# A change to a kernel

A Trainium2 kernel in raw Bass. Each change is traced through the code before it is run; then its result is given, and at the end why.

## The inputs

From the reference program:

~~~python
kernel_name = 'mk_recurrent_d2_jaxref_r8_05c400'
~~~

The reference program's inputs, by name, type and shape:

~~~text
L0_attn_X: float32 [4, 1024, 128]
L0_attn_W_qkv: float32 [128, 3072]
L0_attn_W_out: float32 [1024, 128]
L0_ffn_router_w: float32 [8, 128]
L0_ffn_w_fc: float32 [8, 512, 128]
L0_ffn_w_proj: float32 [8, 128, 512]
L0_ffn_shared_fc: float32 [512, 128]
L0_ffn_shared_proj: float32 [128, 512]
L1_attn_dt: float32 [64]
L1_attn_A: float32 [64]
L1_attn_Bmat: float32 [128, 64]
L1_attn_C: float32 [64, 128]
L1_attn_D: float32 [128]
L1_attn_norm_w: float32 [128]
L1_ffn_w_gate: float32 [352, 128]
L1_ffn_w_up: float32 [352, 128]
L1_ffn_w_down: float32 [128, 352]
~~~

## The kernel

This version passes the check below. Parts that the changes do not touch are left out, as marked.

~~~python
import concourse.bass as bass
from concourse import mybir
from contextlib import ExitStack
F32 = mybir.dt.float32
F32R = mybir.dt.float32r
U32 = mybir.dt.uint32
ALU = mybir.AluOpType
ACT = mybir.ActivationFunctionType
AX = mybir.AxisListType
B, T, D = 4, 1024, 128
NT = B * T
P = 128
TILES = NT // P
TPB = T // P
CH = 512
NCH = NT // CH
H, DH = 16, 64
PAIRS = H // 2
# ... lines 19 to 25 stand in the diff
IB = [(0, 128), (128, 128), (256, 96)]
# ... lines 27 to 29 left out
def attention_early(nc, ctx, g):
    sb, pb, sem = g.scope(ctx)
    g.qkv = sb("qkv_raw", [P, PAIRS, 3, 2 * DH], F32)
    g.wout = sb("wout_raw", [P, PAIRS, D], F32)
    g.w_hi = sb("w_hi", [P, 2, 2 * DH], F32R)
    g.w_lo = sb("w_lo", [P, 2, 2 * DH], F32R)
    g.wv_hi = sb("wv_hi", [P, PAIRS, 2 * DH], F32R)
    g.wv_lo = sb("wv_lo", [P, PAIRS, 2 * DH], F32R)
    g.wo = [sb(f"wo{i}", [P, D], F32) for i in range(2)]
# ... lines 39 to 44 stand in the diff
    g.V = [sb(f"V{p}", [P, TPB, 2 * DH], F32) for p in range(2)]
    g.attn_w_in = sem("attn_w_in")
# ... lines 47 to 50 left out
def rest_of_w_qkv(nc, g, src):
    nc.gpsimd.tensor_tensor(g.w_lo[:, :, :].rearrange("p c d -> p (c d)"), src,
                            g.w_hi[:, :, :].rearrange("p c d -> p (c d)").bitcast(F32), ALU.subtract).then_inc(g.wlo_staged, 1)
def layer0_norm_and_router(nc, ctx, g):
    sb, pb, sem = g.scope(ctx)
    x_tok = g.x_tok[:, :].rearrange("p (n d) -> p n d", d=D)
# ... lines 57 to 74 left out
    before = sb("before", [P, P], F32)
    ones = sb("ln_ones", [P, P], F32)
# ... lines 77 to 83 stand in the diff
    fills = sb("fills", [P, E], F32)
    ends = sb("ends", [P, E], F32)
# ... lines 86 to 93 left out
    ps_lg = [pb(f"ps_lg{i}", [P, TPB * E]) for i in range(2)]
    ps_n = [pb(f"ps_n{i}", [P, TILES * E]) for i in range(2)]
    x_in = [sem(f"x_in{b}") for b in range(B)]
    consts_in = sem("consts_in")
    zeros_done = sem("zeros_done")
    zeroed = sem("zeroed")
    mh_done = sem("mh_done")
    stats_done = sem("stats_done")
    var_done = sem("var_done")
    rstd_done = sem("rstd_done")
    xn_done = sem("xn_done")
    xt_ready = sem("xt_ready")
    hi_done = sem("hi_done")
    lo_done = sem("lo_done")
# ... lines 108 to 117 left out
    def cols(b):
        return slice(b * T, (b + 1) * T)
    with nc.Block() as block:
        @block.sync
        def _(sp):
            for b in range(B):
                sp.dma_start(x_tok[:, tiles(b), :], g.inp["X"][b].rearrange("(n p) d -> p n d", p=P)).then_inc(x_in[b], 16)
                if b == 0:
                    for dst, src in ((g.ident, "ident_d"), (rw_raw, "router_wT"), (iota8, "iota8_d"), (before, "before_d"),
                                     (tile_no, "tile_no_d"), (row_no, "row_no_d")):
                        sp.dma_start(dst[:, :], g.inp[src]).then_inc(consts_in, 16)
                    sp.dma_start(carry[:, :, :], g.inp["carry_d"]).then_inc(consts_in, 16)
# ... lines 130 to 135 stand in the diff
                sp.dma_start(rows[k], zeros[:, :]).then_inc(zeroed, 16)
            sp.wait_ge(zeroed, 64)
        @block.gpsimd
        def _(pool):
            nc.gpsimd.memset(mhalf[:, :], -0.5).then_inc(mh_done, 1)
            pool.wait_ge(mh_done, 1)
            for b in range(B):
                pool.wait_ge(var_done, b + 1)
                nc.gpsimd.tensor_tensor(rstd[:, b, :], var_eps[:, b, :], mhalf[:, :], ALU.pow).then_inc(rstd_done, 1)
                if b == 0:
                    nc.gpsimd.memset(ones[:, :], 1.0).then_inc(mh_done, 1)
                    nc.gpsimd.memset(zeros[:, :], 0.0).then_inc(zeros_done, 1)
            pool.wait_ge(rstd_done, B)
            pool.wait_ge(mh_done, 2)
            pool.wait_ge(zeros_done, 1)
            nc.gpsimd.memset(g.ones_r[:, :].bitcast(F32), 1.0).then_inc(g.preset, 1)
            nc.gpsimd.memset(g.mxw[:, :, :], 0.0).then_inc(g.preset, 1)
            nc.gpsimd.memset(g.V[1][:, TPB - 2:TPB, :], 0.0).then_inc(g.preset, 1)
            nc.gpsimd.memset(g.probs[:, :, :, :], 0.0).then_inc(g.preset, 1)
# ... lines 155 to 157 left out
            pool.sem_inc(g.add_done, ADD0 - 1)
# ... lines 159 to 162 left out
        def _(act):
# ... lines 164 to 170 stand in the diff
            nc.scalar.activation(g.w_hi[:, :, :], g.qkv[:, 0, 0:2, :], ACT.Copy).then_inc(g.w_staged, 1)
            act.wait_ge(gap_done, B)
            nc.scalar.activation(ratio[:, :], gap[:, :], ACT.Exp).then_inc(ratio_done, 1)
        @block.vector
        def _(v):
# ... lines 176 to 198 left out
            def low(b):
                v.wait_ge(hi_done, b + 1)
                nc.vector.tensor_tensor(g.xl[:, cols(b)], ps_t[b % 2][:, :], g.xh[:, cols(b)].bitcast(F32), ALU.subtract).then_inc(lo_done, 1)
# ... lines 202 to 271 left out
        def _(pe):
# ... lines 273 to 300 left out
            pe.wait_ge(picks_done, B)
# ... lines 302 to 305 left out
def expert_tiles(nc, ctx, g, routed):
    sb, pb, sem = g.scope(ctx)
# ... lines 308 to 338 stand in the diff
    ps_o = [pb(f"{tag}ps_o{i}", [P, CH]) for i in range(NO)]
# ... lines 340 to 349 stand in the diff
    hi_done = sem(tag + "hi_done")
    lo_done = sem(tag + "lo_done")
    down_done = sem(tag + "down_done")
    o_done = sem(tag + "o_done")
    y_ready = sem(tag + "y_ready")
# ... lines 355 to 366 stand in the diff
        gate_done = sem("gate_done")
    def is_int(i, value):
        return isinstance(i, int) and i == value
# ... lines 370 to 378 stand in the diff
        return near(i, q, NB)
    def turns(eng, body):
        body(0)
        if LAST > 1:
# ... lines 383 to 402 stand in the diff
                pe.wait_ge(x_in[s], i * 16 + 16)
# ... lines 404 to 419 stand in the diff
                    xh, xl = x_hi[s % NX][:, :], x_lo[s % NX][:, :]
# ... lines 421 to 427 left out
                nc.tensor.matmul(z, wl[:, w], xh, start=False, stop=True).then_inc(z_ready, 1)
# ... lines 429 to 440 stand in the diff
                nc.tensor.matmul(o, wh[:, w], h_hi[:, q % NH, :], start=j == 0, stop=False)
                nc.tensor.matmul(o, wl[:, w], h_hi[:, q % NH, :], start=False, stop=False)
                nc.tensor.matmul(o, wh[:, w], h_lo[:, q % NH, :], start=False, stop=j == FT - 1).then_inc(down_done, 1)
            def token_rows(i, s):
                pe.wait_ge(o_done, NO + i * NS + s + 1)
                pe.wait_ge(y_done, i * NS + s + 1)
# ... lines 447 to 454 stand in the diff
                        tokens(*tile(i, s + 1))
                    if blk(i, q - LAG):
# ... lines 457 to 489 stand in the diff
            def relu(i, q):
                act.wait_ge(z_ready, i * NB + q + 1)
                act.wait_ge(sq_done, i * NB + q + 1)
                nc.scalar.activation(r[:, q % NZ, :], ps_z[q % NZ][:, :], ACT.Relu).then_inc(relu_done, 1)
            def high(i, q):
                act.wait_ge(sq_done, NZ + i * NB + q + 1)
                act.wait_ge(down_done, i * NB + q + 1)
                nc.scalar.activation(h_hi[:, q % NH, :], r2[:, q % NH, :], ACT.Copy).then_inc(hi_done, 1)
            def result(i, s):
                act.wait_ge(down_done, NH + (i * NS + s + 1) * FT)
                if routed:
                    act.wait_ge(y_ready, i * NS + s + 1)
                    dst = oT[s % NO][:, :]
# ... lines 503 to 650 stand in the diff
    KT = T // P
# ... lines 652 to 657 stand in the diff
    P0 = 2
    PRESETS = 6
    HEADS = [slice(x * DH, (x + 1) * DH) for x in range(2)]
    qkv, wout, w_hi, w_lo, wv_hi, wv_lo, wo = g.qkv, g.wout, g.w_hi, g.w_lo, g.wv_hi, g.wv_lo, g.wo
    probs, psum_k, mask, ones, ones_r, mxw, V = g.probs, g.psum_k, g.mask, g.ones, g.ones_r, g.mxw, g.V
    w_in, preset, w_staged, wlo_staged, add_done = g.attn_w_in, g.preset, g.w_staged, g.wlo_staged, g.add_done
# ... lines 664 to 670 left out
    raw = sb("attn_raw", [P, CH], F32)
# ... lines 672 to 678 stand in the diff
    ps_v = pb("ps_v", [P, CH])
    ps_x = pb("ps_x", [P, CH])
# ... lines 681 to 693 left out
    picked = sem("picked")
# ... lines 695 to 700 stand in the diff
    LIST = [name for names in VISIT for name in names]
    FIRST = ["K0", "Q0", "K1", "V0", "V1", "Q1", "V2", "max0", "V3"]
    FIRST_MAX = {"Q0": range(0, 4), "K1": range(4, KT)}
    LAST = ["out0", "den1", "out1"]
# ... lines 705 to 737 left out
    with nc.Block() as block:
        @block.sync
# ... lines 740 to 756 stand in the diff
                names = FIRST if n is None else LAST if n is N else LIST
# ... lines 758 to 908 left out
        def _(act):
# ... lines 910 to 914 left out
            def read(n, name, par):
# ... lines 916 to 918 left out
                if name[0] in "KQ":
                    nc.scalar.activation((k_hi if name[0] == "K" else q_hi)[par][:, chunk(name)], ps_x[:, :], ACT.Copy).then_inc(hi_done, 1)
                elif name[0] == "V":
                    two = int(name[1]) + (0 if n is None else 2 - 2 * par)
                    rows = V_next[:, two * 2:two * 2 + 2, :].rearrange("p t d -> p (t d)")
                    if n is not None and two == 0:
                        act.wait_ge(v_moved[1], n // 2 * 16 + 16)
# ... lines 926 to 931 stand in the diff
            act.wait_ge(preset, PRESETS)
            nc.scalar.activation(warm[:, :], ones[:, 0:1], ACT.Exp)
            act.sem_inc(p_done, P0)
            for name in FIRST:
                read(None, name, 0)
                if name == "V2":
                    nc.scalar.activation(w_hi[:, :, :], qkv[:, 1, 0:2, :], ACT.Copy).then_inc(w_staged, 1)
            for n, par in pairs(act):
                for t in range(STEPS):
# ... lines 941 to 953 left out
                    if p == VISITS // 2:
                        act.wait_ge(attn_done, n * 2 + 2)
                        keep_values(n * 2 + 2)
# ... lines 957 to 962 stand in the diff
        @block.gpsimd
        def _(pool):
# ... lines 965 to 981 stand in the diff
# ... lines 982 to 995 left out
        def _(v):
# ... lines 997 to 1005 left out
            def low(n, name, par):
                hi, lo = (k_hi, k_lo) if name[0] == "K" else (q_hi, q_lo)
                v.wait_ge(hi_done, rounded(n, name))
                nc.vector.tensor_tensor(lo[par][:, chunk(name)], ps_x[:, :], hi[par][:, chunk(name)].bitcast(F32), ALU.subtract).then_inc(xv_done, 1)
            def shifts(n, name):
                hf = int(name[3])
                v.wait_ge(x_ready, nth(n, name))
                nc.vector.tensor_tensor(shift[hf][:, :].rearrange("p (j q) -> p j q", j=4),
                                        ps_x[:, 0:P].unsqueeze(1).to_broadcast([P, 4, P]),
                                        mask[:, :].unsqueeze(2).to_broadcast([P, 4, P]), ALU.mult).then_inc(shift_done, 1)
                v.wait_ge(shift_done, 1 if n is None else n * 2 + (2 if hf else 3))
                v.sem_inc(xv_done, 1)
            def inverse(n, hf, part):
                cols = slice(part * P, (part + 1) * P)
                v.wait_ge(xa_done, reads(n, f"den{hf}"))
# ... lines 1021 to 1026 stand in the diff
                v.wait_ge(raw_done, k)
                nc.vector.tensor_tensor(attn[:, :], raw[:, :], rden[:, :], ALU.mult).then_inc(attn_done, 1)
            def add_out(n, name):
                pair = (n + N - 1) % N
# ... lines 1031 to 1037 stand in the diff
                if name[0] in "KQ":
                    low(None, name, 0)
# ... lines 1040 to 1045 left out
            for n, par in pairs(v):
# ... lines 1047 to 1069 left out
                step(9)
# ... lines 1071 to 1076 stand in the diff
                step(13)
# ... lines 1078 to 1114 left out
def layer1(nc, ctx, g):
    sb, pb, sem = g.scope(ctx)
# ... lines 1117 to 1121 left out
    LAST = NCH - 1
# ... lines 1123 to 1172 left out
    ps_x = ps_a[:, 0:CH]
# ... lines 1174 to 1177 left out
    x_in = [sem(f"x1_in{b}") for b in range(B)]
    c_in = sem("l1_consts_in")
    w_in = sem("l1_weights_in")
# ... lines 1181 to 1194 left out
    y_ready = sem("y_ready")
    y_done = sem("y_done")
# ... lines 1197 to 1217 left out
    o_done = sem("o_done")
    stored = sem("stored")
    def rows(b):
        return slice(b * TPB, (b + 1) * TPB)
    def blocks(ap):
        return ap.rearrange("p (n k) -> p n k", k=BLK)
# ... lines 1224 to 1233 left out
    def first(c):
# ... lines 1235 to 1248 left out
    with nc.Block() as block:
# ... lines 1250 to 1266 left out
        def _(pool):
# ... lines 1268 to 1314 left out
            def body(c):
                n = streams_before(c)
                if not first(c):
                    pool.wait_ge(hT_ready, c)
                for i, end in enumerate((A_END, 2 * QS if no_input(c) else B_END)):
                    pool.wait_ge(q_step, steps_before(c) + end)
                    scaled(hq[:, i * HT:(i + 1) * HT, :].rearrange("p t (n k) -> p (t n) k", k=BLK), q_h[i],
                           n + i).then_inc(hq_done, 1)
                    if i == 0 and not last(c):
                        hidden(c + 1, 0)
                        hidden(c + 1, 1)
                if not no_input(c):
                    quantised_input(c + 3, steps_before(c) + X_END, n + 2)
            chunks(body)(pool)
        @block.scalar
        def _(act):
# ... lines 1331 to 1334 left out
            def weights():
                act.wait_ge(wT_ready, 1)
                for k in range(2):
                    nc.scalar.activation(wT_gu[:, k * INNER:(k + 1) * INNER], ps_c[:, k * CH:k * CH + INNER], ACT.Copy)
                for j, (lo, n) in enumerate(IB):
                    ins = nc.scalar.activation(wT_dn[0:n, j, :], ps_d[0:n, j * P:(j + 1) * P], ACT.Copy)
                ins.then_inc(wT_done, 1)
# ... lines 1342 to 1364 left out
            def gate(c):
                act.wait_ge(dn_ready, c + 1)
                if not first(c):
                    act.wait_ge(pr2_done, c)
                nc.scalar.activation(g1[:, :], ps_x, ACT.Silu).then_inc(g1_done, 1)
# ... lines 1370 to 1395 left out
            def body(c):
                if not first(c):
                    gate(c - 1)
                if not no_hidden(c):
                    input_T(c + 2)
                if first(c):
                    recurrence(0)
                if not no_result(c):
                    finish(c - 2)
                act.wait_ge(hT_ready, c + 1)
                for j, (lo, n) in enumerate(IB):
                    ins = nc.scalar.activation(hqT[0:n, j, :], ps_h[j][0:n, :], ACT.Copy)
                ins.then_inc(hT_done, 1)
                if not no_hidden(c):
                    gate_up(c + 2)
                if first(c):
                    recurrence(1)
# ... lines 1413 to 1417 left out
        def _(v):
# ... lines 1419 to 1436 left out
            def moments(b):
# ... lines 1438 to 1442 left out
                gate = g.gate[:, b * T:(b + 1) * T]
# ... lines 1444 to 1488 left out
            def body(c):
                hA, hB = ((h[:, bass.ds(c % 2, 1), i * HT:(i + 1) * HT, :].rearrange("p a t (n k) -> p (a t n) k", k=BLK),
                           *(a[:] for a in q_h[i])) for i in range(2))
                v.wait_ge(h_done, c * TC + HT)
                if not first(c):
                    v.wait_ge(hq_done, 2 * c - 1)
                quantise(nc, v, q_step, steps_before(c), [hA])
                if not no_result(c):
                    gated(c - 2)
                v.wait_ge(h_done, c * TC + TC)
                if not first(c):
                    v.wait_ge(hq_done, 2 * c)
                if no_input(c):
                    quantise(nc, v, q_step, steps_before(c) + QS, [hB])
                else:
                    v.wait_ge(xq_done, c + 3)
                    quantise(nc, v, q_step, steps_before(c) + QS, [hB, (input_rows(c + 3), *(a[:] for a in q_x))])
                if first(c):
                    states_of(1)
# ... lines 1508 to 1520 left out
        def _(pe):
# ... lines 1522 to 1528 left out
            def weights():
                pe.wait_ge(wq_done, 2)
                pe.wait_ge(ud_done, 1)
                for k in range(2):
                    for j, (lo, n) in enumerate(IB):
                        nc.tensor.transpose(ps_c[:, k * CH + lo:k * CH + lo + n], wq_gu[0:n, 3 * k + j, :], g.ident[0:n, 0:n])
                for j, (lo, n) in enumerate(IB):
                    ins = nc.tensor.transpose(ps_d[0:n, j * P:(j + 1) * P], wq_dn[:, lo:lo + n], g.ident[:, :])
                ins.then_inc(wT_ready, 1)
            def state_inputs(b):
# ... lines 1539 to 1550 left out
                for k in range(HALF):
                    cols = slice(k * CH, (k + 1) * CH)
# ... lines 1553 to 1567 left out
            def token_rows(c):
                pe.wait_ge(pr2_done, c + 1)
                for t in range(TC):
                    o = ps_o[:, t * P:(t + 1) * P]
                    nc.tensor.matmul(o, pr2[:, t * P:(t + 1) * P], g.ident[:, :], start=True, stop=False)
                    ins = nc.tensor.matmul(o, g.ident[:, :], x1[:, bass.ds(c * TC + t, 1), :].rearrange("p a d -> p (a d)"), start=False, stop=True)
                ins.then_inc(o_ready, 1)
# ... lines 1575 to 1597 left out
            def body(c):
# ... lines 1599 to 1633 left out
        def sb(name, shape, dt):
            return ctx.enter_context(nc.sbuf_tensor(name, shape, dt))
        def pb(name, shape):
            return ctx.enter_context(nc.psum_tensor(name, shape, F32))
        def sem(name):
            return ctx.enter_context(nc.semaphore(name))
        return sb, pb, sem
def program(nc, args, out):
# ... lines 1642 to 1649 stand in the diff
        g.x_tok = sb("x_tok", [P, NT], F32)
        g.gate = g.x_tok
# ... lines 1652 to 1671 left out
def layouts(np, a):
    c = np.ascontiguousarray
    def both(fc, proj):
        n = fc.shape[0]
        up = fc.transpose(0, 2, 1)
        dn = proj.transpose(0, 2, 1).reshape(n, FT, P, D).transpose(0, 2, 1, 3).reshape(n, P, FF)
        return c(np.concatenate([up, dn], axis=2).reshape(n * P, 2 * FF))
    wq = a["L0_attn_W_qkv"].reshape(D, PAIRS, 2 * DH, 3)
    carry = np.ones((P, E, TILES), np.float32)
    carry[:, :, 0] = 0.0
    mask = np.zeros((2, DH, 4), np.float32)
    for j in range(4):
        mask[:, j, j] = -1.0
    return {
# ... lines 1686 to 1694 left out
        "shared_d": both(a["L0_ffn_shared_fc"][None], a["L0_ffn_shared_proj"][None]),
# ... lines 1696 to 1701 stand in the diff
        "C_d": c(np.concatenate([a["L1_attn_C"]] * 2)),
# ... lines 1703 to 1721 left out
~~~

## The check

Each version is built for the chip and then run in the instruction-level simulator with its race detector on. The run must end, and the outputs must be finite and agree with the reference within bounds. A version can fail by a data race, a semaphore race, a deadlock, NaN or inf, wrong values, a read of memory that it has not written, or a refusal by the build. The simulator fills memory that was never written with NaN and refuses most reads of bytes that still belong to an earlier tile.

## Change 1, to the kernel above

~~~diff
--- before.py
+++ after.py
@@ -19,7 +19,8 @@
 RING = 8
 ADD0 = 8
 E, FF = 8, 512
-ROUTED = -(-(2 * NT // CH + E - 1) // 4) * 4
+ROUTED = 2 * NT // CH + E - 1
+ROW = D + 1
 FT = FF // P
 S = 64
 INNER = 352
@@ -39,6 +40,7 @@
     g.probs = sb("probs", [P, RING, 2, CH], F32)
     g.psum_k = [sb(f"psum_k{h}", [P, 2, CH], F32) for h in range(2)]
     g.mask = sb("mask", [P, 4], F32)
+    g.place = sb("place", [P, 2, TILES], U32)
     g.ones = sb("ones", [P, DH], F32)
     g.ones_r = sb("ones_r", [P, P], F32R)
     g.mxw = sb("mxw", [P, 2, DH], F32)
@@ -77,7 +79,7 @@
     carry = sb("carry", [P, E, TILES], F32)
     tile_no = sb("tile_no", [P, ROUTED], F32)
     row_no = sb("row_no", [P, 1], F32)
-    zeros = sb("zeros", [P, ROUTED * CH * D // P // 4], F32)
+    zeros = sb("zeros", [P, ROUTED * CH * ROW // P // 4], F32)
     in_tile = sb("in_tile", [P, E, TILES], F32)
     up_to = sb("up_to", [P, E, TILES], F32)
     count = sb("count", [P, E], U32)
@@ -130,6 +132,7 @@
             sp.dma_start(g.qkv[:, :, :, :], g.inp["qkv_d"]).then_inc(g.attn_w_in, 16)
             sp.dma_start(g.wout[:, :, :], g.inp["wout_d"]).then_inc(g.attn_w_in, 16)
             sp.dma_start(g.mask[:, :], g.inp["mask_d"]).then_inc(g.attn_w_in, 16)
+            sp.dma_start(g.place[:, :, :], g.inp["place_d"]).then_inc(g.attn_w_in, 16)
             sp.wait_ge(zeros_done, 1)
             rows = g.rows[:, :].rearrange("(k p n) d -> k p (n d)", k=4, p=P)
             for k in range(4):
@@ -164,7 +167,7 @@
             for b in range(B):
                 act.wait_ge(xt_ready, b + 1)
                 nc.scalar.activation(g.xh[:, cols(b)], ps_t[b % 2][:, :], ACT.Copy).then_inc(hi_done, 1)
-            act.wait_ge(g.attn_w_in, 48)
+            act.wait_ge(g.attn_w_in, 64)
             nc.scalar.activation(g.wo[0][:, :], g.wout[:, 0, :], ACT.Copy)
             nc.scalar.activation(g.wo[1][:, :], g.wout[:, 1, :], ACT.Copy)
             nc.scalar.activation(g.wv_hi[:, :, :], g.qkv[:, :, 2, :], ACT.Copy)
@@ -308,31 +311,37 @@
     tag = "r_" if routed else "s_"
     NTI = ROUTED if routed else NCH
     NS = 4
-    NI = NTI // NS
+    NI = -(-NTI // NS)
     NB = NS * FT
     LAST = NI - 1
+    NTL = NTI - LAST * NS
+    NBL = NTL * FT
     LAG = 5
     SPLIT = 2
     NZ = 4
     NH = 8
     NO = 2
-    NW = 2 if routed else 1
+    NW = NS if routed else 1
     NX = 2
     r = sb(tag + "relu", [P, NZ, CH], F32)
     r2 = sb(tag + "relu2", [P, NH, CH], F32)
     h_hi = sb(tag + "h_hi", [P, NH, CH], F32R)
     h_lo = sb(tag + "h_lo", [P, NH, CH], F32R)
-    w_raw = [sb(f"{tag}w_raw{s}", [P, 2 * FF], F32) for s in range(NS if routed else 1)]
-    w_hi = [sb(f"{tag}w_hi{s}", [P, 2 * FF], F32R) for s in range(NW)]
-    w_lo = [sb(f"{tag}w_lo{s}", [P, 2 * FF], F32R) for s in range(NW)]
     if routed:
+        w = [sb(f"{tag}w{s}", [P, 4 * FF], F32R) for s in range(NS)]
+        w_hi = [t[:, 0:2 * FF] for t in w]
+        w_lo = [t[:, 2 * FF:4 * FF] for t in w]
         w_row = [sb(f"{tag}w_row{s}", [P, 1], U32) for s in range(NS)]
-        x_raw = [sb(f"{tag}x_raw{s}", [P, CH // P, D], F32) for s in range(NS)]
+        x_raw = [sb(f"{tag}x_raw{s}", [P, CH // P, ROW], F32) for s in range(NS)]
         x_hi = [sb(f"{tag}x_hi{s}", [P, CH], F32R) for s in range(NX)]
         x_lo = [sb(f"{tag}x_lo{s}", [P, CH], F32R) for s in range(NX)]
         oT = [sb(f"{tag}oT{s}", [P, CH], F32) for s in range(NO)]
         y_row = [sb(f"{tag}y_row{s}", [P, CH // P, D], F32) for s in range(NS)]
+        y_at = [sb(f"{tag}y_at{s}", [P, CH // P, 1], U32) for s in range(NS)]
     else:
+        w_raw = sb("s_w_raw", [P, 2 * FF], F32)
+        w_hi = [sb("s_w_hi", [P, 2 * FF], F32R)]
+        w_lo = [sb("s_w_lo", [P, 2 * FF], F32R)]
         oT_all = sb("s_oT", [P, NT], F32)
         y = [sb(f"y{k}", [P, TILES, D], F32) for k in range(2)]
     ps_z = [pb(f"{tag}ps_z{i}", [P, CH]) for i in range(NZ)]
@@ -340,10 +349,6 @@
     ps_2 = pb(tag + "ps_2", [P, 2 * CH])
     ps_x, ps_y = ps_2[:, 0:CH], ps_2[:, CH:2 * CH]
     w_in = [sem(f"{tag}w_in{s}") for s in range(NS if routed else 1)]
-    uphi_done = sem(tag + "uphi_done")
-    dnhi_done = sem(tag + "dnhi_done")
-    uplo_done = sem(tag + "uplo_done")
-    dnlo_done = sem(tag + "dnlo_done")
     z_ready = sem(tag + "z_ready")
     relu_done = sem(tag + "relu_done")
     sq_done = sem(tag + "sq_done")
@@ -355,12 +360,15 @@
     if routed:
         x_in = [sem(f"x_in{s}") for s in range(NS)]
         row_done = sem("row_done")
+        at_done = sem("at_done")
         xt_ready = sem("xt_ready")
         xhi_done = sem("xhi_done")
         xlo_done = sem("xlo_done")
         y_done = sem("y_done")
         y_out = [sem(f"y_out{s}") for s in range(NS)]
     else:
+        whi_done = sem("s_whi_done")
+        wlo_done = sem("s_wlo_done")
         y_in = [[sem(f"y_in{b}{k}") for k in range(2)] for b in range(B)]
         sum_step = sem("sum_step")
         sum_done = sem("sum_done")
@@ -370,9 +378,11 @@
     def near(i, k, n):
         if k < 0:
             return None if is_int(i, 0) else (i - 1, k + n)
-        if k >= n:
-            return None if is_int(i, LAST) else (i + 1, k - n)
-        return i, k
+        if is_int(i, LAST):
+            return (i, k) if k < n * NTL // NS else None
+        return (i, k) if k < n else (i + 1, k - n)
+    def blocks(i):
+        return range(NBL if is_int(i, LAST) else NB)
     def tile(i, s):
         return near(i, s, NS)
     def blk(i, q):
@@ -383,20 +393,33 @@
             with eng.Fori(1, LAST) as i:
                 body(i)
         body(LAST)
+    def batch_at(i, s):
+        t = i * NS + s
+        return t // 2 - 2 if t % 2 == 0 and t >= 4 else None
     with nc.Block() as block:
         @block.sync
         def _(sp):
             if not routed:
-                sp.dma_start(w_raw[0][:, :], g.inp["shared_d"]).then_inc(w_in[0], 16)
+                sp.dma_start(w_raw[:, :], g.inp["shared_d"]).then_inc(w_in[0], 16)
+                for b in range(B):
+                    for k in range(2):
+                        first = 1 + k * NT + b * T
+                        sp.dma_start(y[k][:, b * TPB:(b + 1) * TPB, :],
+                                     g.results[first:first + T, :].rearrange("(n p) d -> p n d", p=P)).then_inc(y_in[b][k], 16)
                 return
             def load(i, s):
                 sp.dma_start(x_raw[s][:, :, :], g.rows[bass.ds((i * NS + s) * CH, CH), :].rearrange("(n p) d -> p n d", p=P)).then_inc(x_in[s], 16)
+            def reload(i, s):
+                sp.wait_ge(xt_ready, (i - 1) * NS + s + 1)
+                sp.wait_ge(at_done, (i - 1) * NS + s + 1)
+                load(i, s)
             for s in range(NS):
                 load(0, s)
-            with sp.Fori(1, NI) as i:
+            with sp.Fori(1, LAST) as i:
                 for s in range(NS):
-                    sp.wait_ge(xt_ready, (i - 1) * NS + s + 1)
-                    load(i, s)
+                    reload(i, s)
+            for s in range(NTL):
+                reload(LAST, s)
         @block.tensor
         def _(pe):
             def tokens(i, s):
@@ -404,16 +427,16 @@
                 if not (is_int(i, 0) and s == 0):
                     pe.wait_ge(xlo_done, i * NS + s)
                 for t in range(CH // P):
-                    ins = nc.tensor.transpose(ps_x[:, t * P:(t + 1) * P], x_raw[s][:, t, :], g.ident[:, :])
+                    ins = nc.tensor.transpose(ps_x[:, t * P:(t + 1) * P], x_raw[s][:, t, 0:D], g.ident[:, :])
                 ins.then_inc(xt_ready, 1)
             def up(i, q):
                 s, j = divmod(q, FT)
                 if j == 0:
                     if routed:
                         pe.wait_ge(xlo_done, i * NS + s + 1)
-                        pe.wait_ge(uplo_done, i * NS + s + 1)
+                        pe.wait_ge(w_in[s], i * 16 + 16)
                     elif is_int(i, 0) and s == 0:
-                        pe.wait_ge(uplo_done, 1)
+                        pe.wait_ge(wlo_done, 1)
                 pe.wait_ge(relu_done, i * NB + q + 1)
                 w = slice(j * P, (j + 1) * P)
                 if routed:
@@ -429,12 +452,8 @@
             def down(i, q):
                 s, j = divmod(q, FT)
                 if j == 0:
-                    if routed:
-                        pe.wait_ge(dnlo_done, i * NS + s + 1)
-                    elif is_int(i, 0) and s == 0:
-                        pe.wait_ge(dnlo_done, 1)
                     pe.wait_ge(o_done, i * NS + s + 1)
-                pe.wait_ge(lo_done, NH + i * NB + q + 1)
+                pe.wait_ge(lo_done, i * NB + q + 1)
                 w = slice(FF + j * P, FF + (j + 1) * P)
                 wh, wl = w_hi[s % NW], w_lo[s % NW]
                 o = ps_o[s % NO][:, :]
@@ -447,8 +466,15 @@
                 for t in range(CH // P):
                     ins = nc.tensor.transpose(ps_y[:, t * P:(t + 1) * P], oT[s % NO][:, t * P:(t + 1) * P], g.ident[:, :])
                 ins.then_inc(y_ready, 1)
+            def shared_rows(b):
+                pe.wait_ge(o_done, NO + 2 * b + 2)
+                if b:
+                    pe.wait_ge(sum_step, b)
+                for t in range(TPB):
+                    ins = nc.tensor.transpose(ps_2[:, t * P:(t + 1) * P], oT_all[:, b * T + t * P:b * T + (t + 1) * P], g.ident[:, :])
+                ins.then_inc(y_ready, 1)
             def body(i):
-                for q in range(NB):
+                for q in blocks(i):
                     s, j = divmod(q, FT)
                     up(i, q)
                     if routed and j == 0 and tile(i, s + 1):
@@ -457,33 +483,23 @@
                         down(*blk(i, q - LAG))
                     if routed and j == 0 and tile(i, s - 3):
                         token_rows(*tile(i, s - 3))
+                    if not routed and j == 0 and batch_at(i, s) is not None:
+                        shared_rows(batch_at(i, s))
             pe.sem_inc(down_done, NH)
             pe.sem_inc(y_ready, NO)
             if routed:
                 tokens(0, 0)
             turns(pe, body)
-            for q in range(NB - LAG, NB):
+            for q in range(NBL - LAG, NBL):
                 down(LAST, q)
             if routed:
-                for s in range(NS - 3, NS):
+                for s in range(NTL - 3, NTL):
                     token_rows(LAST, s)
                 return
-            for b in range(B):
-                pe.wait_ge(o_done, NO + 2 * b + 2)
-                if b:
-                    pe.wait_ge(sum_step, b)
-                for t in range(TPB):
-                    ins = nc.tensor.transpose(ps_2[:, t * P:(t + 1) * P], oT_all[:, b * T + t * P:b * T + (t + 1) * P], g.ident[:, :])
-                ins.then_inc(y_ready, 1)
+            for b in range(2, B):
+                shared_rows(b)
         @block.scalar
         def _(act):
-            def weights(i, s, part):
-                cols = slice(part * FF, (part + 1) * FF)
-                if part == 0:
-                    act.wait_ge(w_in[s], i * 16 + 16)
-                elif not (is_int(i, 0) and s < NW):
-                    act.wait_ge(down_done, NH + (i * NS + s - NW + 1) * FT)
-                nc.scalar.activation(w_hi[s % NW][:, cols], w_raw[s][:, cols], ACT.Copy).then_inc((uphi_done, dnhi_done)[part], 1)
             def tokens(i, s):
                 act.wait_ge(xt_ready, i * NS + s + 1)
                 nc.scalar.activation(x_hi[s % NX][:, :], ps_x, ACT.Copy).then_inc(xhi_done, 1)
@@ -503,148 +519,135 @@
                 else:
                     dst = oT_all[:, bass.ds((i * NS + s) * CH, CH)]
                 nc.scalar.activation(dst, ps_o[s % NO][:, :], ACT.Copy).then_inc(o_done, 1)
-            def store(i, s):
-                act.wait_ge(y_done, i * NS + s + 2)
-                act.dma_start(g.results[bass.ds((i * NS + s) * CH, CH), :].rearrange("(n p) d -> p n d", p=P), y_row[s][:, :, :]).then_inc(y_out[s], 16)
+            def token_rows(i, s):
+                act.wait_ge(y_ready, NO + i * NS + s + 1)
+                if not is_int(i, 0):
+                    act.wait_ge(y_out[s], i * 64)
+                nc.scalar.activation(y_row[s][:, :, :].rearrange("p t d -> p (t d)"), ps_y, ACT.Copy).then_inc(y_done, 1)
+            def gate(b):
+                act.wait_ge(sum_done, b + 1)
+                rows = g.gate[:, b * TPB * D:(b + 1) * TPB * D]
+                nc.scalar.activation(rows, rows, ACT.Silu).then_inc(gate_done, 1)
             def body(i):
-                for q in range(NB):
+                for q in blocks(i):
                     s, j = divmod(q, FT)
                     relu(i, q)
                     if blk(i, q - SPLIT):
                         high(*blk(i, q - SPLIT))
                     if routed and j == 0 and tile(i, s + 1):
                         tokens(*tile(i, s + 1))
-                    if routed and j == 1 and tile(i, s + 1):
-                        weights(*tile(i, s + 1), 0)
-                    if routed and j == 2:
-                        if not (is_int(i, 0) and s == 0):
-                            weights(i, s, 1)
-                        if tile(i, s - 3):
-                            store(*tile(i, s - 3))
+                    if routed and j == 1 and tile(i, s - 3):
+                        token_rows(*tile(i, s - 3))
                     if j == 3 and tile(i, s - 2):
                         result(*tile(i, s - 2))
             act.sem_inc(relu_done, NZ)
             act.sem_inc(o_done, NO)
             if routed:
+                act.sem_inc(y_done, 1)
                 tokens(0, 0)
-            weights(0, 0, 0)
-            weights(0, 0, 1)
+            else:
+                act.wait_ge(w_in[0], 16)
+                nc.scalar.activation(w_hi[0][:, :], w_raw[:, :], ACT.Copy).then_inc(whi_done, 1)
             turns(act, body)
-            for q in range(NB - SPLIT, NB):
+            for q in range(NBL - SPLIT, NBL):
                 high(LAST, q)
-            for s in range(NS - 2, NS):
+            for s in range(NTL - 2, NTL):
                 result(LAST, s)
             if routed:
-                for s in range(NS - 3, NS):
-                    store(LAST, s)
-                for s in range(NS):
-                    act.wait_ge(y_out[s], 16 * NI)
+                for s in range(NTL - 3, NTL):
+                    token_rows(LAST, s)
                 return
             for b in range(B):
-                act.wait_ge(sum_done, b + 1)
-                rows = g.gate[:, b * TPB * D:(b + 1) * TPB * D]
-                nc.scalar.activation(rows, rows, ACT.Silu).then_inc(gate_done, 1)
+                gate(b)
         @block.gpsimd
         def _(pool):
             if not routed:
-                for b in range(B):
-                    for k in range(2):
-                        for t in range(b * TPB, (b + 1) * TPB):
-                            nc.gpsimd.indirect_dma_start(y[k][:, t, :], None, g.results[:, :],
-                                                         bass.IndirectOffsetOnAxis(ap=g.pos[:, k, t:t + 1], axis=0)).then_inc(y_in[b][k], 16)
                 return
             def weight_rows(i, s):
                 if not is_int(i, 0):
-                    pool.wait_ge(dnlo_done, (i - 1) * NS + s + 1)
+                    pool.wait_ge(down_done, NH + ((i - 1) * NS + s + 1) * FT)
                 nc.gpsimd.tensor_copy(w_row[s][:, :], g.tile_w[:, bass.ds(i * NS + s, 1)]).then_inc(row_done, 1)
             def weights(s):
-                nc.gpsimd.indirect_dma_start(w_raw[s][:, :], None, g.inp["experts_d"],
+                nc.gpsimd.indirect_dma_start(w[s][:, :].bitcast(F32), None, g.w_split[:, :],
                                              bass.IndirectOffsetOnAxis(ap=w_row[s][:, 0:1], axis=0)).then_inc(w_in[s], 16)
-            def body(i):
-                for q in range(NB):
-                    s, j = divmod(q, FT)
+            def places(i, s):
+                pool.wait_ge(x_in[s], i * 16 + 16)
+                if not is_int(i, 0):
+                    pool.wait_ge(y_out[s], i * 64)
+                nc.gpsimd.tensor_copy(y_at[s][:, :, :], x_raw[s][:, :, D:ROW].bitcast(U32)).then_inc(at_done, 1)
+            def store(i, s):
+                pool.wait_ge(at_done, i * NS + s + 1)
+                pool.wait_ge(y_done, i * NS + s + 2)
+                for t in range(CH // P):
+                    nc.gpsimd.indirect_dma_start(g.results[:, :], bass.IndirectOffsetOnAxis(ap=y_at[s][:, t, 0:1], axis=0),
+                                                 y_row[s][:, t, :], None).then_inc(y_out[s], 16)
+            def turn(i):
+                for s in range(NTL if is_int(i, LAST) else NS):
                     ahead = tile(i, s + NS - 1)
-                    if j == 2 and ahead:
+                    if ahead:
+                        weight_rows(*ahead)
                         pool.wait_ge(row_done, ahead[0] * NS + ahead[1] + 1)
-                    pool.wait_ge(relu_done, NZ + i * NB + q + 1)
-                    pool.wait_ge(lo_done, i * NB + q + 1)
-                    nc.gpsimd.tensor_tensor(r2[:, q % NH, :], r[:, q % NZ, :], r[:, q % NZ, :], ALU.mult).then_inc(sq_done, 1)
-                    if j == 1 and ahead:
-                        weight_rows(*ahead)
-                    if j == 2 and ahead:
                         weights(ahead[1])
-            pool.sem_inc(sq_done, NZ)
+                    if tile(i, s - 3):
+                        store(*tile(i, s - 3))
+                    places(i, s)
             for s in range(NS - 1):
                 weight_rows(0, s)
             pool.wait_ge(row_done, NS - 1)
             for s in range(NS - 1):
                 weights(s)
-            turns(pool, body)
+            turns(pool, turn)
+            for s in range(NTL - 3, NTL):
+                store(LAST, s)
+            for s in range(NS):
+                pool.wait_ge(y_out[s], 64 * (NI if s < NTL else LAST))
         @block.vector
         def _(v):
-            def rest(i, s, part):
-                cols = slice(part * FF, (part + 1) * FF)
-                v.wait_ge((uphi_done, dnhi_done)[part], i * NS + s + 1)
-                nc.vector.tensor_tensor(w_lo[s % NW][:, cols], w_raw[s][:, cols], w_hi[s % NW][:, cols].bitcast(F32),
-                                        ALU.subtract).then_inc((uplo_done, dnlo_done)[part], 1)
             def tokens(i, s):
                 v.wait_ge(xhi_done, i * NS + s + 1)
                 nc.vector.tensor_tensor(x_lo[s % NX][:, :], ps_x, x_hi[s % NX][:, :].bitcast(F32), ALU.subtract).then_inc(xlo_done, 1)
             def square(i, q):
                 v.wait_ge(relu_done, NZ + i * NB + q + 1)
-                v.wait_ge(lo_done, i * NB + q + 1)
                 nc.vector.tensor_tensor(r2[:, q % NH, :], r[:, q % NZ, :], r[:, q % NZ, :], ALU.mult).then_inc(sq_done, 1)
             def low(i, q):
                 v.wait_ge(hi_done, i * NB + q + 1)
                 nc.vector.tensor_tensor(h_lo[:, q % NH, :], r2[:, q % NH, :], h_hi[:, q % NH, :].bitcast(F32), ALU.subtract).then_inc(lo_done, 1)
-            def token_rows(i, s):
-                v.wait_ge(y_ready, NO + i * NS + s + 1)
-                if not is_int(i, 0):
-                    v.wait_ge(y_out[s], i * 16)
-                nc.vector.tensor_copy(y_row[s][:, :, :].rearrange("p t d -> p (t d)"), ps_y).then_inc(y_done, 1)
-            def body(i):
-                for q in range(NB):
-                    s, j = divmod(q, FT)
-                    if not routed:
-                        square(i, q)
-                    if blk(i, q - SPLIT):
-                        low(*blk(i, q - SPLIT))
-                    if not routed:
-                        continue
-                    if j == 0 and tile(i, s + 1):
-                        tokens(*tile(i, s + 1))
-                    if j == 1 and tile(i, s + 1):
-                        rest(*tile(i, s + 1), 0)
-                    if j == 1 and tile(i, s - 3):
-                        token_rows(*tile(i, s - 3))
-                    if j == 2 and not (is_int(i, 0) and s == 0):
-                        rest(i, s, 1)
-            v.sem_inc(lo_done, NH)
-            if routed:
-                v.sem_inc(y_done, 1)
-                tokens(0, 0)
-            else:
-                v.sem_inc(sq_done, NZ)
-            rest(0, 0, 0)
-            rest(0, 0, 1)
-            turns(v, body)
-            for q in range(NB - SPLIT, NB):
-                low(LAST, q)
-            if routed:
-                for s in range(NS - 3, NS):
-                    token_rows(LAST, s)
-                return
             gate = g.gate[:, :].rearrange("p (t d) -> p t d", d=D)
-            for b in range(B):
+            def weighted(b):
                 v.wait_ge(y_ready, NO + b + 1)
                 for k in range(2):
-                    v.wait_ge(y_in[b][k], TPB * 16)
+                    v.wait_ge(y_in[b][k], 16)
                     for t in range(b * TPB, (b + 1) * TPB):
                         other = ps_2[:, t % TPB * P:(t % TPB + 1) * P] if k == 0 else gate[:, t, :]
                         ins = nc.vector.scalar_tensor_tensor(gate[:, t, :], y[k][:, t, :], g.weight[:, k, t:t + 1], other, ALU.mult, ALU.add)
                     ins.then_inc((sum_step, sum_done)[k], 1)
                     if k == 0:
                         v.wait_ge(sum_step, b + 1)
+            def body(i):
+                for q in blocks(i):
+                    s, j = divmod(q, FT)
+                    square(i, q)
+                    if blk(i, q - SPLIT):
+                        low(*blk(i, q - SPLIT))
+                    if not routed:
+                        if j == 0 and batch_at(i, s) is not None:
+                            weighted(batch_at(i, s))
+                        continue
+                    if j == 0 and tile(i, s + 1):
+                        tokens(*tile(i, s + 1))
+            v.sem_inc(sq_done, NZ)
+            if routed:
+                tokens(0, 0)
+            else:
+                v.wait_ge(whi_done, 1)
+                nc.vector.tensor_tensor(w_lo[0][:, :], w_raw[:, :], w_hi[0][:, :].bitcast(F32), ALU.subtract).then_inc(wlo_done, 1)
+            turns(v, body)
+            for q in range(NBL - SPLIT, NBL):
+                low(LAST, q)
+            if routed:
+                return
+            for b in range(2, B):
+                weighted(b)
 def layer0_attention(nc, ctx, g):
     sb, pb, sem = g.scope(ctx)
     N = B * PAIRS
@@ -652,6 +655,8 @@
     STEPS = 2 * KT
     VISITS = STEPS // 2
     SCALE = DH ** -0.5
+    QW = 2 * FF * E // N
+    QUARTERS = 2 * FF // QW
     EARLY = 3
     PARTS = 4
     ADDS = KT - 1
@@ -672,7 +677,10 @@
     attn = sb("attn", [P, CH], F32)
     mxh = sb("mxh", [P, 2, 4, 2], F32)
     warm = sb("warm", [P, 1], F32)
-    x_rows = sb("x_rows", [P, D], F32)
+    x_rows = sb("x_rows", [P, 2, ROW], F32)
+    we = sb("we_raw", [P, QW], F32)
+    we_hi = sb("we_hi", [P, QW], F32R)
+    we_lo = sb("we_lo", [P, QW], F32R)
     at_rows = sb("at_rows", [P, 2, 1], U32)
     ps_s = [pb(f"ps_s{i}", [P, 2, CH]) for i in range(2)]
     ps_m = pb("ps_m", [P, 2, CH])
@@ -695,6 +703,10 @@
     scattered = sem("scattered")
     attn_done = sem("attn_done")
     xs_in = sem("xs_in")
+    we_in = sem("we_in")
+    we_hi_done = sem("we_hi_done")
+    we_lo_done = sem("we_lo_done")
+    we_out = sem("we_out")
     v_moved = [sem(f"v_moved{p}") for p in range(2)]
     VISIT = [("out0", "K0"), ("den1", "Q0"), ("max1", "V0"), ("K1",), ("out1",), ("den0", "Q1"), ("max0", "V1"), ()]
     LATE = ("K1", "out1")
@@ -740,17 +752,31 @@
         def _(sp):
             def move(p):
                 sp.dma_start(V[p][:, :, :], V_next[:, :, p * 2 * DH:(p + 1) * 2 * DH]).then_inc(v_moved[p], 16)
+            def expert_part(n):
+                rows, col = bass.ds(n // QUARTERS * P, P), n % QUARTERS * QW
+                sp.wait_ge(we_lo_done, n + 1)
+                sp.dma_start(g.w_split[rows, bass.ds(col, QW)], we_hi[:, :].bitcast(F32)).then_inc(we_out, 16)
+                sp.dma_start(g.w_split[rows, bass.ds(col + 2 * FF, QW)], we_lo[:, :].bitcast(F32)).then_inc(we_out, 16)
+            def load_part(n):
+                sp.dma_start(we[:, :], g.inp["experts_d"][bass.ds(n // QUARTERS * P, P), bass.ds(n % QUARTERS * QW, QW)]).then_inc(we_in, 16)
+            load_part(0)
             sp.wait_ge(xa_done, AHEAD["a"])
             move(0)
             with sp.Fori(0, N // 2) as i:
                 n = i * 2
                 sp.wait_ge(v_ready, n * 2 + 1)
                 move(1)
+                expert_part(n)
+                load_part(n + 1)
                 batch = bass.ds((n + 2) // PAIRS % B * T, T)
                 sp.dma_start(xs_hi[:, :].bitcast(F32), g.xh[:, batch].bitcast(F32)).then_inc(xs_in, 16)
                 sp.dma_start(xs_lo[:, :].bitcast(F32), g.xl[:, batch].bitcast(F32)).then_inc(xs_in, 16)
                 sp.wait_ge(xa_done, reads(n + 1, "V1"))
                 move(0)
+                expert_part(n + 1)
+                load_part((n + 2) % N)
+            sp.wait_ge(we_in, (N + 1) * 16)
+            sp.wait_ge(we_out, N * 32)
         @block.tensor
         def _(pe):
             def bank_free(n, name):
@@ -926,6 +952,11 @@
                     nc.scalar.activation(rows, ps_x[:, :], ACT.Copy).then_inc(xa_done, 1)
                 else:
                     nc.scalar.activation(den[:, :], ps_x[:, :], ACT.Copy).then_inc(xa_done, 1)
+            def expert_part(n):
+                act.wait_ge(we_in, n * 16 + 16)
+                if not (isinstance(n, int) and n == 0):
+                    act.wait_ge(we_out, n * 32)
+                nc.scalar.activation(we_hi[:, :], we[:, :], ACT.Copy).then_inc(we_hi_done, 1)
             def keep_values(k):
                 act.wait_ge(v_ready, k)
                 nc.scalar.activation(raw[:, :], ps_v[:, :], ACT.Copy).then_inc(raw_done, 1)
@@ -957,6 +988,7 @@
                     for name in VISIT[p][1:]:
                         read(n, name, 1 - par)
                     if p == VISITS - 1:
+                        expert_part(n)
                         stage(n, par)
             keep_values(N * 2 + 1)
             read(N, "den1", 0)
@@ -965,17 +997,18 @@
             pool.wait_ge(w_staged, 2)
             rest_of_w_qkv(nc, g, qkv[:, 1, 0:2, :].rearrange("p c d -> p (c d)"))
             def pick(n):
-                nc.gpsimd.tensor_copy(x_rows[:, :], g.x_tok[:, bass.ds(n * D, D)]).then_inc(picked, 1)
+                nc.gpsimd.tensor_copy(x_rows[:, :, 0:D], g.x_tok[:, bass.ds(n * D, D)].unsqueeze(1).to_broadcast([P, 2, D])).then_inc(picked, 1)
+                nc.gpsimd.tensor_copy(x_rows[:, :, D:ROW].bitcast(U32), g.place[:, :, bass.ds(n, 1)]).then_inc(picked, 1)
                 nc.gpsimd.tensor_copy(at_rows[:, :, :], g.pos[:, :, bass.ds(n, 1)]).then_inc(picked, 1)
             def scatter(k):
                 nc.gpsimd.indirect_dma_start(g.rows[:, :], bass.IndirectOffsetOnAxis(ap=at_rows[:, k, 0:1], axis=0),
-                                             x_rows[:, :], None).then_inc(scattered, 16)
+                                             x_rows[:, k, :], None).then_inc(scattered, 16)
             pick(0)
             for n, par in pairs(pool):
                 for t in range(STEPS):
                     hf, kt = divmod(t, KT)
                     if t == 1:
-                        pool.wait_ge(picked, n * 2 + 2)
+                        pool.wait_ge(picked, n * 3 + 3)
                     if kt == 1:
                         pool.wait_ge(x_ready, nth(n, "den1") if hf else nth(n, "den0") - len(LIST))
                     if kt:
@@ -1021,6 +1054,9 @@
                 ins = nc.vector.reciprocal(rden[:, cols], den[:, cols])
                 if part == PARTS - 1:
                     ins.then_inc(rden_done, 1)
+            def expert_part(n):
+                v.wait_ge(we_hi_done, n + 1)
+                nc.vector.tensor_tensor(we_lo[:, :], we[:, :], we_hi[:, :].bitcast(F32), ALU.subtract).then_inc(we_lo_done, 1)
             def normalise(n, hf):
                 k = n * 2 + (1 if hf else 2)
                 v.wait_ge(rden_done, k)
@@ -1031,7 +1067,7 @@
                 v.wait_ge(x_ready, nth(n, name))
                 tok = bass.ds(pair // PAIRS * T + int(name[3]) * CH, CH)
                 nc.vector.tensor_tensor(g.sT[:, tok], ps_x[:, :], g.sT[:, tok], ALU.add).then_inc(xv_done, 1)
-            v.wait_ge(w_in, 48)
+            v.wait_ge(w_in, 64)
             v.wait_ge(preset, PRESETS)
             nc.vector.memset(attn[:, :], 0.0).then_inc(attn_done, 1)
             for name in FIRST:
@@ -1071,6 +1107,7 @@
                 add_out(n, "out1")
                 step(10)
                 step(11)
+                expert_part(n)
                 inverse(n, 0, 0)
                 step(12)
                 low(n, "Q1", nxt)
@@ -1642,8 +1679,9 @@
     g = Shared(nc)
     g.inp = args
     g.out = out
-    g.rows = nc.dram_tensor("rows", (ROUTED * CH, D), F32, kind="Internal").ap()
-    g.results = nc.dram_tensor("results", (ROUTED * CH, D), F32, kind="Internal").ap()
+    g.rows = nc.dram_tensor("rows", (ROUTED * CH, ROW), F32, kind="Internal").ap()
+    g.w_split = nc.dram_tensor("w_split", (E * P, 4 * FF), F32, kind="Internal").ap()
+    g.results = nc.dram_tensor("results", (1 + 2 * NT, D), F32, kind="Internal").ap()
     with ExitStack() as ctx:
         sb, pb, sem = g.scope(ctx)
         g.ident = sb("ident", [P, P], F32)
@@ -1696,6 +1734,7 @@
         "qkv_d": c(wq.transpose(0, 1, 3, 2)),
         "wout_d": c(a["L0_attn_W_out"].reshape(PAIRS, P, D).transpose(1, 0, 2)),
         "mask_d": c(mask.reshape(P, 4)),
+        "place_d": c(1 + np.arange(2 * NT, dtype=np.uint32).reshape(2, TILES, P).transpose(2, 0, 1)),
         "dt_d": c(np.tile(a["L1_attn_dt"], 2).reshape(P, 1)),
         "A_d": c(np.tile(a["L1_attn_A"], 2).reshape(P, 1)),
         "Bmat_d": c(a["L1_attn_Bmat"]),
~~~

### Trace

1. Diff in order.
- `ROUTED` 24 → 23, new `ROW` = 129; `zeros` resized; new `g.place` loaded on `attn_w_in`, whose waits go 48 → 64.
- `expert_tiles`: `NI` rounds up, `NTL`/`NBL` size the last turn, `NW` 2 → 4, a pre-split `w`, `y_at`, weight-split semaphores removed, `at_done`, `whi_done`, `wlo_done` added; `near`, `blocks`, `batch_at`; SP loads y and `reload`; PE waits; `token_rows` to ScalarE; squares to VectorE; GpSimd scatters results.
- Attention: `we`, `we_hi`, `we_lo`, four semaphores, `expert_part` on SP, ScalarE and VectorE, and `x_rows` with a place column.
- DRAM `rows`, `w_split`, `results`; input `place_d`.

2. Shapes. 2·4096/512 + 7 = 23. `rows` has 11776 rows; with k=4 and p=128, n = 23, so a row of `rows[k]` holds 23·129 = 2967 elements. `zeros` holds 23·512·129/128/4 = 2967. They match. `place_d` gives `place[p,k,n]` = 1 + k·4096 + n·128 + p, from 1 to 8192, inside the 8193 rows of `results`. The three earlier DMAs on `attn_w_in` plus `place` give 64.

3. Place bits. GpSimd copies U32 to U32. The values stay below 2^24, so an fp32 path is exact. The DMAs keep fp32 type and do not cast. PE reads only `x_raw[s][:, t, 0:D]`. `pick` now makes three increments, and the wait is `n * 3 + 3`. Closed.

4. Routed turn counts. NI=6, LAST=5, NTL=3, NBL=12. `near(5,3,4)` gives 3 < 3 false, so None; `near(5,12,16)` gives 12 < 12 false. At i=4, GpSimd's ahead tiles are (4,3), (5,0), (5,1), (5,2). SP reloads i=1..4 and then three tiles, 23 in all. The tail stores are tiles 20, 21, 22; the final `y_out` waits are 384 for s<3 and 320 for s=3. Consistent.

5. Could slot reuse of `w` race? Tile t+3 uses the slot of t-1. `weight_rows` waits `down_done` for the previous tile of that slot, and down follows up in PE order. PE then waits `w_in[s]` at `i * 16 + 16`. For `x_raw`, SP waits both readers through `xt_ready` and `at_done`. For `y_row` and `y_at`, ScalarE and GpSimd wait `y_out[s]` at i·64, the sum of four DMAs per use, with none of the next use issued before. Closed.

6. `square` lost its `lo_done` wait. Square q=8 writes `r2` slot 0, last read by high(0) and low(0). It waits relu(8), which waits up(8), which follows down(0) on PE at q=5, and down(0) waits `lo_done` ≥ 1. The removal of the `NH` offset fits that wait. Closed by `pe.wait_ge(lo_done, i * NB + q + 1)`.

7. Routed tail. result(22) waits `y_ready` ≥ 23, that is 2 + 21, met when PE has transposed tile 20. PE needs `y_done` ≥ 21, which ScalarE gave with tile 19 inside the last body. No cycle.

8. Shared phase. `batch_at` gives 0 at t=4 and 1 at t=6. shared_rows(0) waits results 0 and 1, the second issued by ScalarE at t=3. `sum_step` protects `ps_2` for the next batch. Each `y_in` receives one DMA, hence 16. Closed.

9. Does the padding race? Padded rows carry place 0, so several indirect DMAs of a store write row 0 of `results` with nothing between them. The Trainium skill's DMA page says that duplicate indices in one DMA leave one writer's data, and that DMAs are not ordered without a semaphore. Every padded value is 0 and row 0 is never read, since `first = 1 + k * NT + b * T`. Values hold; whether the detector flags it is open. This comes after attention.

10. Attention part sizes. QW = 1024·8/32 = 256, QUARTERS = 4, N = 32 parts cover 8 experts. `we_in` gets 33 increments of 16 and SP waits 33·16; `we_out` gets 32 per part. `we_hi` is rewritten only after `we_out` ≥ n·32, and `we` only after `we_lo_done` ≥ n+1. Data ordering is sound. The added SBUF is 3·1024 + 520 + 256 = 3848 bytes; the total cannot be formed.

11. Where does SP stop? In the loop with n=0 it runs `sp.wait_ge(v_ready, n * 2 + 1)`, `move(1)`, then `expert_part(n)`, which begins `sp.wait_ge(we_lo_done, n + 1)`. Only afterwards does it issue the loads of `xs_hi` and `xs_lo`. VectorE gives `we_lo_done` after `step(11)` of iteration 0, after `v.wait_ge(we_hi_done, n + 1)`. ScalarE gives `we_hi_done` only under `if p == VISITS - 1:`, p=7, after the reads of earlier visits.

12. Does any read before p=7 need the xs load queued behind that wait? The PE lines that read `xs_hi` are left out, so the consumer has to be fixed from printed lines. `VISIT[2]` holds V0. ScalarE calls `read(n, name, 1 - par)`, so at n=0 with par=0, `two` = 0 + 2 - 2·1 = 0, and it waits `v_moved[1]` ≥ 16. An even iteration thus begins overwriting `V_next` chunk 0, after both pairs' values have been moved out. Iteration 1 fills chunks 2 and 3, and SP then moves them after `reads(n + 1, "V1")`. So V0 of iteration n produces values for pairs n+2 and n+3.

13. The loaded batch is `(n + 2) // PAIRS % B`. At n=6 that is batch 1, the batch of pairs 8 and 9, which V0 of iteration 6 needs. Could K and Q be the consumers instead? They are computed one pair ahead: iteration 6 computes pair 7, still batch 0. The load comes after `v_ready` ≥ 2n+1; ScalarE takes `keep_values(n * 2 + 2)` only at p=4, so 2n+1 belongs near the start of the iteration, and a K or Q reader would have its source replaced under it. A copy left from iteration n-2 would hold batch 0 at n=6, wrong for pairs 8 and 9. The xs load of iteration n therefore feeds V0 of the same iteration.

14. Chain at n=0: SP waits `we_lo_done` ≥ 1; VectorE waits `we_hi_done` ≥ 1; ScalarE reaches p=7 only after reading V0 at p=2; that read needs the V0 product from PE, which needs the xs load; SP has not issued it. The load sits behind the wait in SP's own stream, and no other printed engine issues it. `load_part(0)` before the loop does not help, because the missing event is ScalarE's position and not the data. The cycle closes on every schedule.

15. The second placement, `expert_part(n + 1)` after `move(0)`, has no such successor within its iteration: the next SP action is `move(1)` of the following iteration.

16. Ranking. The SP wait placed ahead of the xs loads is met in the first attention iteration and depends on no timing; its one inference is the left-out PE wait on `xs_in`, fixed by the batch formula and the V0 chunk arithmetic. The unordered writes to row 0 would come later and are only possible. Forecast: the run stops in attention with SP, ScalarE, VectorE and PE waiting on each other.

Verdict before the run: it deadlocks (chance of passing: 17 in 100).

### Result

The version deadlocked.

~~~text
DeadlockException: Deadlock detected!
simulate(): machine quiescent with 7 timeline(s) still parked — deadlock:
  Core 0: DVE waits for PE, PE waits for SP, SP waits for DVE.
  The program has branches, so an instruction said to be still to come may never run.
  Core 0: DVE is stuck at I-2576 (TensorReduce, kernel.py:1035): m_ready (Sem132) is 17 and must be >= 18. PE I-791 (Matmult, kernel.py:842) adds 1 on each pass of its loop, and PE is stuck in that loop at I-7039; 31 more instructions would add to it.
  Core 0: PE is stuck at I-7039 (FusedRegOps, just before kernel.py:812): xs_in (Sem144) is 0 and must be >= 32. SP I-639 (DMACopy, kernel.py:772) would add 16, but comes 9 instructions after I-7021, where SP is stuck; 1 more instruction would add to it.
  Core 0: SP is stuck at I-7021 (FusedRegOps, just before kernel.py:758): we_lo_done (Sem147) is 0 and must be >= 1. DVE I-2621 (TensorTensor, kernel.py:1059) would add 1, but comes 21 instructions after I-2576, where DVE is stuck; 1 more instruction would add to it.
  Core 0: ACT is stuck at I-7056 (FusedRegOps, just before kernel.py:952): x_ready (Sem136) is 14 and must be >= 15. PE I-834 (Matmult, kernel.py:834) adds 1 on each pass of its loop, and PE is stuck in that loop at I-7039; 26 more instructions would add to it.
  Core 0: PL is stuck at I-2199 (RegisterAlu, just before kernel.py:1019): p_done (Sem129) is 8 and must be >= 9. ACT I-1765 (Activation, kernel.py:978) adds 1 on each pass of its loop, and ACT is stuck in that loop at I-7056; 31 more instructions would add to it.
~~~

## Trying a fix

Steps 11 to 14 found this: xs_in is 0 of 32 because SP waits for we_lo_done first. The same slip recurs: VectorE's expert_part(n) precedes low(n, "Q1", nxt), yet ScalarE's p=7 copy follows its V1 read, which likely needs that low to free ps_x. Both orders are mended.

~~~diff
--- before.py
+++ after.py
@@ -767,9 +767,9 @@
                 sp.wait_ge(v_ready, n * 2 + 1)
                 move(1)
-                expert_part(n)
-                load_part(n + 1)
                 batch = bass.ds((n + 2) // PAIRS % B * T, T)
                 sp.dma_start(xs_hi[:, :].bitcast(F32), g.xh[:, batch].bitcast(F32)).then_inc(xs_in, 16)
                 sp.dma_start(xs_lo[:, :].bitcast(F32), g.xl[:, batch].bitcast(F32)).then_inc(xs_in, 16)
+                expert_part(n)
+                load_part(n + 1)
                 sp.wait_ge(xa_done, reads(n + 1, "V1"))
                 move(0)
@@ -988,6 +988,7 @@
                     for name in VISIT[p][1:]:
                         read(n, name, 1 - par)
+                    if p == VISITS // 4:
+                        expert_part(n)
                     if p == VISITS - 1:
-                        expert_part(n)
                         stage(n, par)
             keep_values(N * 2 + 1)
~~~

The xs loads of an iteration no longer wait for VectorE's `expert_part(n)` of that iteration. ScalarE now copies the part at p=2, before its K1 read, which VectorE's add_out(n, "out1") already presupposes, so the wait behind step(11) closes no cycle. Load n and the stores of part n-1 depend only on iteration n-1. Counts and SBUF are unchanged. The remaining risks are the unordered writes to row 0 of results and faults that attention hid in the expert phases. Chance of passing: 66 in 100.

The patched version failed with a data race.

~~~text
RaceCondition: Single-core race (core 0)
WRITE(results) without proper synchronization with prior op WRITE(results) that updates y_out0 to 144, but this WRITE only waited on y_out0 >= 128. Both are SDMA packets (numbered per (queue, engine) ring, over the whole run, in the order their producers registered them): prior is packets on SWDGE queue 0 (qPoolDynamic) engines 0,1,2,3,4,5,6,7,8,9,10,11,12,13,14,15 (#111 on engine 0); current is packets on SWDGE queue 0 (qPoolDynamic) engines 0,1,2,3,4,5,6,7,8,9,10,11,12,13,14,15 (#112 on engine 0): the two DMAs spray these bytes over their engines differently (or the simulator does not know w [cut]
[cut]
~~~

### A second try, on top of the first

The deadlock is gone; the race it hid now shows, the one step 9 left open. Each store adds 4 x 16 = 64 to y_out[s]. The earlier write raises y_out0 from 128 to 144, so it is t=0 of tile 8 (i=2, s=0); the current one, having waited only for 128, is t=1. Padded rows carry place 0 from zeros, so both 128-row groups likely name row 0 of results. The change's scatter loop issues its four DMAs with no wait between them. Equal zeros do not order two writes, and neither does the shared queue. This repair completes each scatter before the next, across tiles too, since padding recurs in other slots. GpSimd issues them all, so its waits in store suffice, and places keep their meaning. The message is cut after the engine lists.

~~~diff
--- before.py
+++ after.py
@@ -579,5 +579,10 @@
                 pool.wait_ge(at_done, i * NS + s + 1)
                 pool.wait_ge(y_done, i * NS + s + 2)
+                before = tile(i, s - 1)
+                if before:
+                    pool.wait_ge(y_out[before[1]], before[0] * 64 + 64)
                 for t in range(CH // P):
+                    if t:
+                        pool.wait_ge(y_out[s], i * 64 + t * 16)
                     nc.gpsimd.indirect_dma_start(g.results[:, :], bass.IndirectOffsetOnAxis(ap=y_at[s][:, t, 0:1], axis=0),
                                                  y_row[s][:, t, :], None).then_inc(y_out[s], 16)
~~~

Every scatter now follows completion of the one before it: within a tile by i*64 + t*16, between tiles by the previous slot's full 64. GpSimd waits only for DMAs that it has already issued, so no cycle arises, and later increments come after each wait. SBUF is unchanged. Repeated place 0 inside one DMA remains, which the run did not report up to tile 8. The shared phase is still untested. Chance of passing: 77 in 100.

The patched version passed the check.

The last run confirms that ordering the scatters ends the race; it was not run on a chip. The patch cures it but adds more order than needed: scatters that share no row wait too. Repeated place 0 inside one DMA remains; giving each padded row its own place, with `results` made longer to hold those rows, would mend that. The printed sizes leave 11776 - 8192 = 3584 padded rows with place 0, but that two row groups of tile 8 hold some of them, and PE's `ps_x` wait, rest on left-out lines; the ScalarE hunk was not tested alone.

## Why change 1 failed

The rule that decides the first fault comes from code and message: a wait holds everything behind it on its queue. The Trainium skill's DMA page agrees that a semaphore wait is served on the issuing sequencer before dispatch, so a chip would hang too. Before the change SP had no wait between `move(1)` and the two xs loads, so they did not depend on VectorE's work after `step(11)` of that iteration.

The second fault has its own rule: two DMAs that write the same bytes of a row need a completion wait between them. Equal data does not supply one, and neither does a shared queue, since a later write is not ordered after an earlier one there. Here, as step 9 says, the writes to row 0 carry zeros and no load reads that row, so this race could not change an output; the check fails a version for the race itself. Before the change each tile was stored by one DMA to its own block of `CH` rows of `results`, so no row was named twice.

The second cycle, through `ps_x`, was removed before any run could show it. It stays likely, because PE's bank wait is left out.

The trace in hindsight. The forecast was right; steps 11 to 14 decided it. Steps 12 and 13 inferred the PE wait from left-out lines, and the message confirms it.

Step 14, "VectorE waits `we_hi_done` ≥ 1", is false as the stopping point: VectorE stops earlier, at `m_ready` 17 of 18, and the reported cycle does not need ScalarE.

Step 15, "the next SP action is `move(1)`", is false: `load_part((n + 2) % N)` comes next, then the `v_ready` wait. Its finding for SP stands, but no step tested VectorE's new wait against Q1 and V1.

Step 9 left open whether the detector flags the padded writes. The first try's run answers that: two scatters into `results` with no wait between them are reported as a race. The patched version orders them, and its values agree with the reference.

To carry over. When a wait is inserted into an engine's in-order stream, list everything issued behind it, DMAs and compute alike, and check that the awaited producer can get there without it. Do the same on each engine that gets a part of the new handshake. When a store becomes a scatter, ask which rows two DMAs can both name, padding included.
